# A change to a kernel

A Trainium2 kernel in Tile for eight cores. Each change is traced through the code before it is run; then its result is given, and at the end why.

## The inputs

From the reference program:

~~~python
kernel_name = 'mk_decoder_postln_d1_seqx_r4_7a6ce6'
~~~

The reference program's inputs, by name, type and shape, before any split over the cores:

~~~text
x: bfloat16 [4, 512, 256]
ctx_1024: bfloat16 [4, 512, 256]
L0_attn_Wq: bfloat16 [256, 256]
L0_attn_bq: bfloat16 [256]
L0_attn_Wk: bfloat16 [256, 256]
L0_attn_bk: bfloat16 [256]
L0_attn_Wv: bfloat16 [256, 256]
L0_attn_bv: bfloat16 [256]
L0_attn_Wo: bfloat16 [256, 256]
L0_attn_bo: bfloat16 [256]
L0_xattn_Wq: bfloat16 [256, 256]
L0_xattn_bq: bfloat16 [256]
L0_xattn_Wk: bfloat16 [256, 256]
L0_xattn_bk: bfloat16 [256]
L0_xattn_Wv: bfloat16 [256, 256]
L0_xattn_bv: bfloat16 [256]
L0_xattn_Wo: bfloat16 [256, 256]
L0_xattn_bo: bfloat16 [256]
L0_ffn_gate_w: bfloat16 [256, 8]
L0_ffn_gate_b: bfloat16 [8]
L0_ffn_w1: bfloat16 [8, 256, 1024]
L0_ffn_b1: bfloat16 [8, 1024]
L0_ffn_w2: bfloat16 [8, 1024, 256]
L0_ffn_b2: bfloat16 [8, 256]
L0_ffn_ws1: bfloat16 [256, 1024]
L0_ffn_bs1: bfloat16 [1024]
L0_ffn_ws2: bfloat16 [1024, 256]
L0_ffn_bs2: bfloat16 [256]
~~~

## The kernel

This version passes the check below.

~~~python
import ml_dtypes
import numpy as np
from contextlib import ExitStack
import concourse.bass as bass
from concourse import mybir
from concourse.masks import make_identity
from concourse.libnrt import PhysicalAddress, get_dma_mask_from_physical, logical_to_physical_core_id
F32 = mybir.dt.float32
BF = mybir.dt.bfloat16
U32 = mybir.dt.uint32
AF = mybir.ActivationFunctionType
ALU = mybir.AluOpType
AX = mybir.AxisListType
PE = mybir.EngineType.PE
ACT = mybir.EngineType.Activation
SP = mybir.EngineType.SP
DVE = mybir.EngineType.DVE
POOL = mybir.EngineType.Pool
NEG = -1e30
LIMIT = 8 * 128 + 7.0
def input_shard_spec():
    return {
        "x": (("core_a", "core_b"), None, None),
        "ctx_1024": (("core_a", "core_b"), None, None),
    }
def _const_bf():
    k = np.arange(128)[:, None]
    q = np.arange(128)[None, :]
    utri = (k <= q).astype(np.float32)
    ones = np.ones((128, 128), np.float32)
    iota = np.tile(np.arange(1, 129, dtype=np.float32)[None, :], (128, 1))
    iota8 = np.tile(np.arange(8, dtype=np.float32)[None, :], (128, 1))
    even = ((np.arange(128) // 16) % 2 == 0).astype(np.float32)[:, None]
    slot = np.arange(1, 129, dtype=np.float32)[:, None]
    return np.concatenate([utri, ones, iota, iota8, even, 1.0 - even, slot], axis=1).astype(ml_dtypes.bfloat16)
def _const_mask():
    m = np.zeros((2, 128, 4, 256), np.float32)
    p = np.arange(128)
    for h in range(2):
        for t in range(2):
            qpos = ((3 - t) if h else t) * 128 + p
            for kb in range(4):
                kpos = kb * 128 + p
                m[h, :, kb, t * 128:(t + 1) * 128] = np.where(kpos[:, None] > qpos[None, :], NEG, 0.0)
    return m.reshape(2, 128, 1024).astype(ml_dtypes.bfloat16)
def kernel(tc, ins, outs):
    nc = tc.nc
    out = outs[0]
    V, S, T, G, P = nc.vector, nc.scalar, nc.tensor, nc.gpsimd, nc.sync
    cb_d = nc.inline_tensor(_const_bf(), name="cbf")
    cm_d = nc.inline_tensor(_const_mask(), name="cmask")
    with ExitStack() as es:
        sb = es.enter_context(tc.sbuf_pool(name="sb", bufs=1))
        wk = es.enter_context(tc.sbuf_pool(name="wk", bufs=2))
        order = ExitStack()
        es.enter_context(order)
        order.enter_context(tc.manual_schedule(engines={PE, ACT, SP}))
        dve_order = ExitStack()
        es.enter_context(dve_order)
        pools = ExitStack()
        cur = {}
        def phase(name, n_big, n_sm):
            pools.close()
            cur["p"] = pools.enter_context(tc.psum_pool(name=name, bufs=1, reuse_waits="tile"))
            cur["n"] = (n_big, n_sm)
        def sm(name, dt=F32):
            return cur["p"].tile([128, 512 if dt is F32 else 1024], dt, name=name, tag="sm", bufs=cur["n"][1])
        def big(name):
            return cur["p"].tile([128, 2, 512], F32, name=name, tag="big", bufs=cur["n"][0])
        phase("psA", 0, 8)
        x = ins["x"]
        ctx = ins["ctx_1024"]
        def wview(key):
            return ins[key].rearrange("(c p) n -> p c n", p=128)
        def wtile(nm):
            return sb.tile([128, 2, 256], BF, name=nm)
        zz = sb.tile([128, 512], BF, name="zz")
        V.memset(zz[:], 0.0)
        orow = sb.tile([128, 520], BF, name="orow")
        V.memset(orow[:], 0.0)
        b2 = sb.tile([128, 256], BF, name="b2")
        V.memset(b2[:], 0.0)
        Cbz = sb.tile([128, 2, 128], BF, name="Cbz")
        V.memset(Cbz[:], 0.0)
        V.memset(Cbz[:, :, 16:17], 1.0)
        def warm(n, w=512, tile=None):
            pz = sm("pz") if tile is None else tile
            for _ in range(n):
                T.matmul(pz[:, 0:w], lhsT=zz[:, 0:128], rhs=zz[:, 0:w], start=True, stop=True, skip_group_check=True)
        for i in range(3):
            warm(2)
        warm(1, 256)
        xs = sb.tile([128, 4, 256], BF, name="xs")
        ident = sb.tile([128, 128], BF, name="ident")
        for h, eng in enumerate((P, S)):
            eng.dma_start(out=xs[:, 2 * h:2 * h + 2], in_=x[0, h * 256:(h + 1) * 256, :].rearrange("(t p) n -> p t n", p=128))
        wk1, wq1, wv1, wo1 = wtile("wk1"), wtile("wq1"), wtile("wv1"), wtile("wo1")
        S.dma_start(out=wq1[:], in_=wview("L0_attn_Wq"))
        S.dma_start(out=wk1[:], in_=wview("L0_attn_Wk"))
        S.preload_act_table_set("natural_log_exp_and_others")
        brow1 = [sb.tile([n, 128], BF, name=f"brow1_{n}") for n in (4, 2)]
        def brow_load(i):
            key = ("L0_attn_bk", "L0_attn_bq", "L0_attn_bv")[i]
            dst = brow1[1][:, :] if i == 2 else brow1[0][2 * i:2 * i + 2, :]
            P.dma_start(out=dst, in_=ins[key].rearrange("(a b) -> a b", b=128))
        brow_load(1)
        brow_load(0)
        h_t = T.partition_id() % 2
        h_g = G.partition_id() % 2
        mask = sb.tile([128, 4, 256], BF, name="mask")
        G.dma_start(out=mask[:], in_=cm_d[bass.ds(h_g, 1), :, :].rearrange("a p (k n) -> (a p) k n", k=4))
        make_identity(nc, ident[:])
        P.dma_start(out=wv1[:], in_=wview("L0_attn_Wv"))
        brow_load(2)
        P.dma_start(out=wo1[:], in_=wview("L0_attn_Wo"))
        cs = sb.tile([128, 4, 256], BF, name="cs")
        P.dma_start(out=cs[:], in_=ctx[0, :, :].rearrange("(t p) n -> p t n", p=128))
        cb = sb.tile([128, 395], BF, name="cb")
        utri = cb[:, 0:128]
        ones = cb[:, 128:256]
        iota = cb[:, 256:384]
        iota8 = cb[:, 384:392]
        xw = sb.tile([128, 4, 2, 256], BF, name="xw")
        for i, key in enumerate(("L0_xattn_Wk", "L0_xattn_Wv", "L0_xattn_Wq", "L0_xattn_Wo")):
            P.dma_start(out=xw[:, i], in_=wview(key))
            if i == 1:
                P.dma_start(out=cb[:], in_=cb_d[:, :])
        brow2 = sb.tile([76, 128], BF, name="brow2")
        r = 0
        brofs = {}
        for key, n in (("L0_xattn_bk", 2), ("L0_xattn_bq", 2), ("L0_ffn_bs1", 8)):
            G.dma_start(out=brow2[r:r + n, :], in_=ins[key].rearrange("(a b) -> a b", b=128))
            brofs[key] = r
            r += n
        G.dma_start(out=brow2[r:r + 64, :], in_=ins["L0_ffn_b1"].rearrange("e (a b) -> (e a) b", b=128))
        brofs["L0_ffn_b1"] = r
        nb2 = r + 64
        xo = sb.tile([128, 2, 256], BF, name="xo")
        for t in range(2):
            G.dma_start(out=xo[:, t, :], in_=x[0, bass.ds(h_g * ((3 - 2 * t) * 128) + t * 128, 128), :])
        bo_b = sb.tile([128, 256], BF, name="bo_b")
        G.dma_start(out=bo_b[:], in_=ins["L0_attn_bo"].rearrange("(a n) -> a n", a=1).to_broadcast([128, 256]))
        for i, key in enumerate(("L0_xattn_bv", "L0_xattn_bo", "L0_ffn_gate_b")):
            n = 8 if i == 2 else 256
            G.dma_start(out=orow[0:1, i * 256:i * 256 + n], in_=ins[key].rearrange("(a b) -> a b", a=1))
        G.dma_start(out=b2[16:17, :], in_=ins["L0_ffn_bs2"].rearrange("(a b) -> a b", a=1))
        gw = sb.tile([128, 2, 8], BF, name="gw")
        P.dma_start(out=gw[:], in_=wview("L0_ffn_gate_w"))
        P.dma_start(out=b2[0:8, :], in_=ins["L0_ffn_b2"][:, :])
        ws1 = sb.tile([128, 2, 1024], BF, name="ws1")
        ws2 = sb.tile([128, 8, 256], BF, name="ws2")
        w1a = sb.tile([128, 8, 2, 1024], BF, name="w1a")
        w2a = sb.tile([128, 8, 8, 256], BF, name="w2a")
        w1 = [w1a[:, e] for e in range(8)]
        w2 = [w2a[:, e] for e in range(8)]
        def moe_weight_loads(after):
            V.tensor_copy(out=ws1[0:1, 0, 0:1], in_=after)
            P.dma_start(out=ws1[:], in_=wview("L0_ffn_ws1"))
            P.dma_start(out=ws2[:], in_=ins["L0_ffn_ws2"].rearrange("(m p) n -> p m n", p=128))
            for e2 in range(3):
                expert_weight_loads(e2)
        def expert_weight_loads(e2):
            pair = slice(2 * e2, 2 * e2 + 2)
            P.dma_start(out=w1a[:, pair], in_=ins["L0_ffn_w1"][pair].rearrange("e (c p) n -> p e c n", p=128))
            P.dma_start(out=w2a[:, pair], in_=ins["L0_ffn_w2"][pair].rearrange("e (m p) n -> p e m n", p=128))
        eps = sb.tile([128, 1], F32, name="eps")
        V.memset(eps[:], 1e-5)
        recv = sb.tile([128, 2, 2, 4, 256], BF, name="recv")
        V.memset(recv[:], 0.0)
        VE = sb.tile([128, 4, 257], BF, name="VE")
        V.memset(VE[:, :, 256:257], 1.0)
        V2 = sb.tile([128, 3, 16, 17], BF, name="V2")
        V.memset(V2[:, :, :, 16:17], 1.0)
        eo = sb.tile([128, 3], F32, name="eo")
        xob = sb.tile([128, 2, 256], F32, name="xob")
        G.tensor_tensor(out=xob[:], in0=xo[:], in1=bo_b[:].unsqueeze(1).to_broadcast([128, 2, 256]), op=ALU.add)
        xT = sb.tile([128, 2, 512], BF, name="xT")
        for h in range(2):
            pts = [sm("pt_x", BF)] * 2 if h == 0 else [sm("pt_x", BF) for c in range(2)]
            for c in range(2):
                for t in range(2):
                    o = c * 256 + t * 128
                    T.transpose(pts[c][:, o:o + 128], xs[:, 2 * h + t, c * 128:(c + 1) * 128], ident[:])
            dst = xT[:, :, h * 256:(h + 1) * 256]
            if h == 0:
                V.tensor_copy(out=dst, in_=pts[0][:, 0:512].rearrange("p (c n) -> p c n", c=2))
            else:
                V.tensor_copy(out=dst[:, 0], in_=pts[0][:, 0:256])
                S.copy(out=dst[:, 1], in_=pts[1][:, 256:512])
        bcol1 = sb.tile([128, 6], F32, name="bcol1")
        def bias_columns(i):
            pt = sm("pt_b1", BF)
            n = 4 - 2 * i
            T.transpose(pt[:, 0:n], brow1[i][:, :], ident[0:n, 0:n])
            V.tensor_copy(out=bcol1[:, 4 * i:4 * i + n], in_=pt[:, 0:n])
        bias_columns(0)
        KT = sb.tile([128, 2, 512], BF, name="KT")
        QT = sb.tile([128, 2, 256], BF, name="QT")
        VT = sb.tile([128, 2, 512], BF, name="VT")
        def project_k(h):
            pks = [sm("pk") for m in range(2)]
            cols = slice(h * 256, (h + 1) * 256)
            for m in range(2):
                for c in range(2):
                    T.matmul(pks[m][:, 0:256], lhsT=wk1[:, c, m * 128:(m + 1) * 128], rhs=xT[:, c, cols],
                             start=c == 0, stop=c == 1)
            V.tensor_scalar(out=KT[:, 0, cols], in0=pks[0][:, 0:256], scalar1=bcol1[:, 0:1], scalar2=None, op0=ALU.add)
            S.activation(out=KT[:, 1, cols], in_=pks[1][:, 0:256], func=AF.Identity, bias=bcol1[:, 1:2])
        def project_v(m):
            pk = sm("pv")
            for c in range(2):
                T.matmul(pk[:], lhsT=wv1[:, c, m * 128:(m + 1) * 128], rhs=xT[:, c, :], start=c == 0, stop=c == 1)
            if m == 0:
                V.tensor_scalar(out=VT[:, 0, :], in0=pk[:], scalar1=bcol1[:, 4:5], scalar2=None, op0=ALU.add)
            else:
                S.activation(out=VT[:, 1, :], in_=pk[:], func=AF.Identity, bias=bcol1[:, 5:6])
        def blk(t):
            return h_t * ((3 - 2 * t) * 128) + t * 128
        for m in range(2):
            pq = sm("pq")
            for t in range(2):
                for c in range(2):
                    T.matmul(pq[:, t * 128:(t + 1) * 128], lhsT=wq1[:, c, m * 128:(m + 1) * 128],
                             rhs=xT[:, c, bass.ds(blk(t), 128)], start=c == 0, stop=c == 1)
            if m == 0:
                V.tensor_scalar(out=QT[:, 0, :], in0=pq[:, 0:256], scalar1=bcol1[:, 2:3], scalar2=None, op0=ALU.add)
            else:
                S.activation(out=QT[:, 1, :], in_=pq[:, 0:256], func=AF.Identity, bias=bcol1[:, 3:4])
        project_k(0)
        bias_columns(1)
        project_k(1)
        PT = sb.tile([128, 4, 256], BF, name="PT")
        for kb in range(4):
            if kb % 2 == 0:
                project_v(kb // 2)
                sc = sm("sc")
            o = sc[:, (kb % 2) * 256:(kb % 2) * 256 + 256]
            for m in range(2):
                T.matmul(o, lhsT=KT[:, m, kb * 128:(kb + 1) * 128], rhs=QT[:, m, :], start=m == 0, stop=False)
            T.matmul(o, lhsT=ident[:], rhs=mask[:, kb, :], start=False, stop=True)
            if kb % 2:
                S.activation(out=PT[:, kb - 1:kb + 1, :].rearrange("p k n -> p (k n)"), in_=sc[:], func=AF.Exp,
                             scale=1.0 / 16)
        cT = sb.tile([128, 2, 384], BF, name="cT")
        xwT = sb.tile([128, 4, 2, 256], BF, name="xwT")
        K2 = [sb.tile([128, 2, 384], BF, name=f"K2_{par}") for par in range(2)]
        bcol = sb.tile([128, nb2], F32, name="bcol")
        def bc(key, i):
            o = brofs[key] + i
            return bcol[:, o:o + 1]
        def xw_transpose(i, eng, later=False):
            pt = sm("pt_w", BF)
            for ec in range(2):
                for fc in range(2):
                    o = ec * 256 + fc * 128
                    T.transpose(pt[:, o:o + 128], xw[:, i, fc, ec * 128:(ec + 1) * 128], ident[:])
            def evac():
                (V.tensor_copy if eng is V else S.copy)(out=xwT[:, i].rearrange("p c n -> p (c n)"), in_=pt[:, 0:512])
            if later:
                return evac
            evac()
        for t in range(4):
            pv = sm("pv2")
            for m in range(2):
                T.matmul(pv[:, 0:256], lhsT=VT[:, m, t * 128:(t + 1) * 128], rhs=wo1[:, m, :], start=m == 0, stop=m == 1)
            (S.copy if t % 2 else V.tensor_copy)(out=VE[:, t, 0:256], in_=pv[:, 0:256])
        for c in range(2):
            pt = sm("pt_c", BF)
            for t in range(3):
                T.transpose(pt[:, t * 128:(t + 1) * 128],
                            cs[:].rearrange("p t n -> p (t n)")[:, bass.ds(2 * blk(t) + c * 128, 128)], ident[:])
            V.tensor_copy(out=cT[:, c, :], in_=pt[:, 0:384])
        def ln_moments(xin, pfx):
            st = wk.tile([128, 6], F32, name="st", tag=f"st{pfx}")
            V.bn_stats(out=st[:], in_=xin)
            mv = wk.tile([128, 2], F32, name="mv", tag=f"mv{pfx}")
            V.bn_aggr(out=mv[:], in_=st[:])
            return mv
        def ln_rstd(mv, pfx):
            ln = wk.tile([128, 1], F32, name="ln", tag=f"ln{pfx}")
            S.activation(out=ln[:], in_=mv[:, 1:2], func=AF.Ln, bias=eps[:])
            rs = wk.tile([128, 1], F32, name="rs", tag=f"rs{pfx}")
            S.activation(out=rs[:], in_=ln[:], func=AF.Exp, scale=-0.5)
            return rs
        def ln_stats(xin, pfx):
            mv = ln_moments(xin, pfx)
            return mv, ln_rstd(mv, pfx)
        def ln_apply(eng, o, xin, mv, rs):
            eng.tensor_scalar(out=o, in0=xin, scalar1=mv[:, 0:1], scalar2=rs[:], op0=ALU.subtract, op1=ALU.mult)
        x1f = sb.tile([128, 2, 256], F32, name="x1f")
        x1l = sb.tile([128, 2, 256], BF, name="x1l")
        x1b = sb.tile([128, 2, 256], BF, name="x1b")
        rsum = sb.tile([128, 66], F32, name="rsum")
        def self_pv(probs):
            po = sm("po")
            for k in range(4):
                T.matmul(po[:, 0:257], lhsT=probs(k), rhs=VE[:, k, :], start=k == 0, stop=k == 3)
            return po
        def self_norm(q, po, ri, eng):
            xp, mv = self_moments([po], [ri], [q])[0]
            self_apply(q, xp, mv, ln_rstd(mv, "a"), eng)
        def self_moments(po, ri, qs):
            n = range(len(po))
            xp = [wk.tile([128, 256], F32, name="xp") for i in n]
            st = [wk.tile([128, 6], F32, name="st", tag="sta") for i in n]
            mv = [wk.tile([128, 2], F32, name="mv", tag="mva") for i in n]
            def recip(i):
                V.reciprocal(out=ri[i], in_=po[i][:, 256:257])
            recip(0)
            for i, q in zip(n, qs):
                V.scalar_tensor_tensor(out=xp[i][:], in0=po[i][:, 0:256], scalar=ri[i], in1=xob[:, q, :], op0=ALU.mult,
                                       op1=ALU.add)
                if i:
                    V.bn_aggr(out=mv[i - 1][:], in_=st[i - 1][:])
                if i + 1 < len(po):
                    recip(i + 1)
                V.bn_stats(out=st[i][:], in_=xp[i][:])
            V.bn_aggr(out=mv[-1][:], in_=st[-1][:])
            return list(zip(xp, mv))
        def self_apply(q, xp, mv, rs, eng):
            ln_apply(V, x1b[:, q, :], xp[:], mv, rs)
            ln_apply(eng, x1f[:, q, :], xp[:], mv, rs)
            eng.tensor_tensor(out=x1l[:, q, :], in0=x1f[:, q, :], in1=x1b[:, q, :], op=ALU.subtract)
        def k2_proj(m):
            pk = sm("pk2")
            for c in range(2):
                T.matmul(pk[:, 0:384], lhsT=xwT[:, 0, c, m * 128:(m + 1) * 128], rhs=cT[:, c, :], start=c == 0, stop=c == 1)
            return pk
        def k2_evac(m, pk, pars=range(2)):
            for par in pars:
                S.activation(out=K2[par][:, m, :], in_=pk[:, 0:384], func=AF.Identity, scale=eo[:, par:par + 1],
                             bias=bkeo[:, 2 * par + m:2 * par + m + 1])
        dve_order.enter_context(tc.manual_schedule(engines={DVE}))
        pt = sm("pt_b", BF)
        T.transpose(pt[:, 0:nb2], brow2[:, :], ident[0:nb2, 0:nb2])
        V.tensor_copy(out=bcol[:], in_=pt[:, 0:nb2])
        V.tensor_copy(out=eo[:], in_=cb[:, 392:395])
        xw_transpose(0, S)
        assert brofs["L0_xattn_bk"] == 0
        pos = [self_pv(lambda k, q=q: PT[:, k, q * 128:(q + 1) * 128]) for q in range(2)]
        xw_transpose(1, S)
        xw_transpose(2, S)
        pk2 = [k2_proj(0), k2_proj(1)]
        xw3_evac = xw_transpose(3, V, later=True)
        xm = self_moments(pos, [rsum[:, 64 + q:65 + q] for q in range(2)], range(2))
        bkeo = sb.tile([128, 4], F32, name="bkeo")
        for par in range(2):
            V.tensor_scalar(out=bkeo[:, 2 * par:2 * par + 2], in0=bcol[:, 0:2], scalar1=eo[:, par:par + 1], scalar2=None,
                            op0=ALU.mult)
        moe_weight_loads(bcol[0:1, 0:1])
        xw3_evac()
        rs1 = [ln_rstd(mv, "a") for _, mv in xm]
        for q in range(2):
            self_apply(q, *xm[q], rs1[q], G)
        k2_evac(0, pk2[0])
        pv3 = [sm("pv3"), sm("pv3")]
        def v2_proj(t):
            o = pv3[t // 2][:, (t % 2) * 256:(t % 2) * 256 + 256]
            for c in range(2):
                T.matmul(o, lhsT=cT[:, c, t * 128:(t + 1) * 128], rhs=xwT[:, 1, c, :], start=c == 0, stop=False)
            T.matmul(o, lhsT=ones, rhs=orow[:, 0:256], start=False, stop=True)
        v2_proj(0)
        v2_proj(1)
        v2_proj(2)
        S.copy(out=V2[:, 0:2, :, 0:16], in_=pv3[0][:].rearrange("p (t h d) -> p t h d", d=16, t=2))
        k2_evac(1, pk2[1], [0])
        def transpose256(src, name, pool=sb, fill=None):
            dst = pool.tile([128, 2, 256], BF, name=name)
            for t in range(2):
                pt = sm("pt_" + name, BF)
                for c in range(2):
                    T.transpose(pt[:, c * 128:(c + 1) * 128], src[:, t, c * 128:(c + 1) * 128], ident[:])
                V.tensor_copy(out=dst[:, :, t * 128:(t + 1) * 128], in_=pt[:, 0:256].rearrange("p (c n) -> p c n", c=2))
                if fill is not None:
                    warm(1, 256, fill)
            return dst
        Q2 = [sb.tile([128, 256], BF, name=f"Q2_{m}") for m in range(2)]
        def project_q2(x1T):
            for m in range(2):
                pq = sm("pq2")
                for c in range(2):
                    T.matmul(pq[:, 0:256], lhsT=xwT[:, 2, c, m * 128:(m + 1) * 128], rhs=x1T[:, c, :], start=c == 0, stop=c == 1)
                if m == 0:
                    V.tensor_scalar(out=Q2[m][:], in0=pq[:, 0:256], scalar1=bc("L0_xattn_bq", m), scalar2=None, op0=ALU.add)
                else:
                    S.activation(out=Q2[m][:], in_=pq[:, 0:256], func=AF.Identity, bias=bc("L0_xattn_bq", m))
        x1T = transpose256(x1b, "x1T")
        V.tensor_copy(out=V2[:, 2, :, 0:16], in_=pv3[1][:, 0:256].rearrange("p (h d) -> p h d", d=16))
        project_q2(x1T)
        V.tensor_scalar(out=K2[1][:, 1, :], in0=pk2[1][:, 0:384], scalar1=bc("L0_xattn_bk", 1), scalar2=eo[:, 1:2],
                        op0=ALU.add, op1=ALU.mult)
        dve_order.close()
        phase("psB", 2, 2)
        units = []
        for c in range(2):
            units += [("own", c, par, gp) for par in range(2) for gp in range(2)]
            if c == 0:
                units += [("nbr", 0, 0, gp) for gp in range(2)]
        pps = {}
        AC = {}
        def scores(u):
            kind, c, par, gp = units[u]
            s2 = big("sc2")
            if kind == "own":
                for gi in range(2):
                    g = gp * 2 + gi
                    rows = slice(32 * g, 32 * g + 32)
                    for kb in range(2):
                        T.matmul(s2[:, gi, kb * 256:(kb + 1) * 256], lhsT=K2[par][rows, c, kb * 128:(kb + 1) * 128],
                                 rhs=Q2[c][rows, :], start=True, stop=True, tile_position=(32 * g, 0))
                pp = wk.tile([128, 2, 2, 256], BF, name="pp", tag="pp", bufs=4)
                S.activation(out=pp[:].rearrange("p a b n -> p a (b n)"), in_=s2[:], func=AF.Exp, scale=0.25)
            else:
                for gi in range(2):
                    g = gp * 2 + gi
                    rows = slice(32 * g, 32 * g + 32)
                    for c2 in range(2):
                        for pa in range(2):
                            o = (c2 * 2 + pa) * 128
                            T.matmul(s2[:, gi, o:o + 128], lhsT=K2[pa][rows, c2, 256:384], rhs=Q2[c2][rows, 128:256],
                                     start=True, stop=True, tile_position=(32 * g, 0))
                pp = wk.tile([128, 2, 2, 2, 128], BF, name="pn", tag="pn", bufs=2)
                S.activation(out=pp[:].rearrange("p g c a n -> p g (c a n)"), in_=s2[:], func=AF.Exp, scale=0.25)
            pps[u] = pp
        def pv_unit(u, c=None):
            kind, cu, par, gp = units[u]
            c = cu if c is None else c
            pp = pps[u]
            if (c, 0) not in AC:
                for q in range(2):
                    AC[c, q] = [sm("AC")[:, 0:272].rearrange("p (a h d) -> p a h d", a=2, h=8), True]
            def mm(q, a, hh, lhsT, kb, last):
                t = AC[c, q]
                T.matmul(t[0][:, a, hh, :], lhsT=lhsT, rhs=V2[:, kb, c * 8 + hh, :], start=t[1], stop=last, skip_group_check=True)
                t[1] = False
            if kind == "own":
                for q in range(2):
                    for gi in range(2):
                        hh = (gp * 2 + gi) * 2 + par
                        for kb in range(2):
                            w = pp[:, gi, kb, q * 128:(q + 1) * 128]
                            if kb == q:
                                mm(q, 0, hh, w, kb, True)
                            mm(q, 1, hh, w, kb, kb == 1 and q == 0)
            else:
                for gi in range(2):
                    for pa in range(2):
                        mm(1, 1, (gp * 2 + gi) * 2 + pa, pp[:, gi, c, pa, :], 2, True)
        tO = sb.tile([128, 2, 2, 2, 128], BF, name="tO")
        def sums(c, q):
            i = 16 * (2 * c + q)
            V.reciprocal(out=rsum[:, i:i + 16].rearrange("p (a h) -> p a h", a=2), in_=AC[c, q][0][:, :, :, 16])
        def combine(c, q):
            t = AC[c, q][0]
            i = 16 * (2 * c + q)
            rr = rsum[:, i:i + 16].rearrange("p (a h) -> p a h", a=2)
            V.tensor_tensor(out=tO[:, q, c].rearrange("p a (h d) -> p a h d", d=16), in0=t[:, :, :, 0:16],
                            in1=rr.unsqueeze(3).to_broadcast([128, 2, 8, 16]), op=ALU.mult)
        OT = sb.tile([128, 2, 2, 128], BF, name="OT")
        po2 = [cur["p"].tile([128, 512], F32, name="po2", tag=f"po2_{q}", bufs=1) for q in range(2)]
        def out_transpose(c, q, eng):
            o = po2[q][:, 256 + c * 128:256 + (c + 1) * 128]
            for a in range(2):
                T.matmul(o, lhsT=tO[:, q, c, a, :], rhs=ident[:], start=False, stop=a == 1, skip_group_check=True)
            (S.copy if eng is S else V.tensor_copy)(out=OT[:, q, c, :], in_=o)
        def out_mm(q, lhsT, rhs, start=False, stop=False):
            T.matmul(po2[q][:, 0:256], lhsT=lhsT, rhs=rhs, start=start, stop=stop, skip_group_check=True)
        def out_proj(c, q):
            out_mm(q, OT[:, q, c, :], xwT[:, 3, c, :], stop=c == 1)
        for u in range(2):
            scores(u)
        for q in range(2):
            out_mm(q, ident[:], x1b[:, q, :], start=True)
            out_mm(q, ones, orow[:, 256:512])
        extra = {}
        for q in range(2):
            out_mm(q, ident[:], x1l[:, q, :])
        extra[7] = lambda: [out_transpose(0, q, V) for q in range(2)]
        extra[9] = lambda: [out_proj(0, q) for q in range(2)]
        for u in range(len(units)):
            kind, c, par, gp = units[u]
            if u + 2 < len(units):
                scores(u + 2)
            pv_unit(u)
            if u in (6, 7):
                pv_unit(u - 2, 1)
            if u in extra:
                extra[u]()
            if u in (3, 5):
                sums(0, u // 4)
                combine(0, u // 4)
        x2b = sb.tile([128, 2, 256], BF, name="x2b")
        dve_order.enter_context(tc.manual_schedule(engines={DVE}))
        pz2 = big("pz2")[:, 0, :]
        warm(1, 512, pz2)
        for q in range(2):
            sums(1, q)
        for q in range(2):
            combine(1, q)
            out_transpose(1, q, S)
        for q in range(2):
            out_proj(1, q)
        warm(4, 512, pz2)
        sts = [ln_moments(po2[q][:, 0:256], "b") for q in range(2)]
        sts = [(mv, ln_rstd(mv, "b")) for mv in sts]
        for q in range(2):
            ln_apply(V, x2b[:, q, :], po2[q][:, 0:256], *sts[q])
        S.preload_act_table_set("gelu_and_others")
        def gate(x2T_, pool, eng, mid=None):
            pg = sm("pg")
            for t in range(2):
                o = pg[:, t * 8:(t + 1) * 8]
                for c in range(2):
                    T.matmul(o, lhsT=x2T_[:, c, t * 128:(t + 1) * 128], rhs=gw[:, c, :], start=c == 0, stop=False)
                T.matmul(o, lhsT=ones, rhs=orow[:, 512:520], start=False, stop=True)
            lg = pool.tile([128, 2, 8], F32, name="lg")
            V.tensor_copy(out=lg[:].rearrange("p t e -> p (t e)"), in_=pg[:, 0:16])
            mx = pool.tile([128, 2, 8], F32, name="mx")
            ix = pool.tile([128, 2, 8], U32, name="ix")
            for t in range(2):
                V.max(out=mx[:, t, :], in_=lg[:, t, :])
            for t in range(2):
                V.max_index(out=ix[:, t, :], in_max=mx[:, t, :], in_values=lg[:, t, :])
            oh = pool.tile([128, 2, 2, 8], F32, name="oh")
            for t in range(2):
                V.tensor_tensor(out=oh[:, t], in0=iota8.unsqueeze(1).to_broadcast([128, 2, 8]),
                                in1=ix[:, t, 0:2].unsqueeze(2).to_broadcast([128, 2, 8]), op=ALU.is_equal)
            Mb = pool.tile([128, 2, 8], BF, name="Mb")
            V.tensor_tensor(out=Mb[:], in0=oh[:, :, 0, :], in1=oh[:, :, 1, :], op=ALU.add)
            df = pool.tile([128, 2], F32, name="df")
            eng.tensor_tensor(out=df[:], in0=mx[:, :, 0], in1=mx[:, :, 1], op=ALU.subtract)
            if mid is not None:
                mid()
            th = pool.tile([128, 2], F32, name="th")
            S.activation(out=th[:], in_=df[:], func=AF.Tanh, scale=0.5)
            wt = pool.tile([128, 2, 2], F32, name="wt")
            eng.tensor_scalar(out=wt[:, :, 0], in0=th[:], scalar1=0.5, scalar2=0.5, op0=ALU.mult, op1=ALU.add)
            eng.tensor_scalar(out=wt[:, :, 1], in0=th[:], scalar1=-0.5, scalar2=0.5, op0=ALU.mult, op1=ALU.add)
            ohw = pool.tile([128, 2, 2, 8], F32, name="ohw")
            for t in range(2):
                eng.tensor_tensor(out=ohw[:, t], in0=oh[:, t], in1=wt[:, t, :].unsqueeze(2).to_broadcast([128, 2, 8]), op=ALU.mult)
            Cf = pool.tile([128, 2, 8], F32, name="Cf")
            eng.tensor_tensor(out=Cf[:], in0=ohw[:, :, 0, :], in1=ohw[:, :, 1, :], op=ALU.add)
            eng.tensor_copy(out=Cbz[:, :, 0:8], in_=Cf[:])
            return Mb, Cf
        hs = sb.tile([128, 8, 256], BF, name="hs")
        def shared1(half, bks=range(2)):
            for bk in bks:
                ph = sm("phs")
                for mi in range(2):
                    m = 4 * half + 2 * bk + mi
                    for c in range(2):
                        T.matmul(ph[:, mi * 256:(mi + 1) * 256], lhsT=ws1[:, c, m * 128:(m + 1) * 128], rhs=x2T[:, c, :],
                                 start=c == 0, stop=c == 1)
                for mi in range(2):
                    m = 4 * half + 2 * bk + mi
                    S.activation(out=hs[:, m, :], in_=ph[:, mi * 256:(mi + 1) * 256], func=AF.Gelu,
                                 bias=bc("L0_ffn_bs1", m))
        x2T = transpose256(x2b, "x2T", fill=pz2)
        def enter_moe():
            phase("psC", 0, 5)
            shared1(0)
        Mb, Cf = gate(x2T, sb, G, enter_moe)
        yac = [cur["p"].tile([128, 512], F32, name=f"yac{t}") for t in range(2)]
        ptb = cur["p"].tile([128, 512], F32, name="ptb")
        yacc = [yac[t][:, 0:256] for t in range(2)]
        dve_order.close()
        shared1(1, [0])
        pp_ = sm("ppos")
        T.matmul(pp_[:, 0:16], lhsT=utri, rhs=Mb[:].rearrange("p t e -> p (t e)"), start=True, stop=False)
        T.matmul(pp_[:, 8:16], lhsT=ones, rhs=Mb[:, 0, :], start=False, stop=True)
        rcl = sb.tile([128, 66], F32, name="rcl")
        G.tensor_scalar(out=rcl[:], in0=rsum[:], scalar1=1e-30, scalar2=1e20, op0=ALU.max, op1=ALU.min)
        rbad = sb.tile([128, 66], BF, name="rbad")
        V.tensor_tensor(out=rbad[:], in0=rcl[:], in1=rsum[:], op=ALU.not_equal)
        T.matmul(pp_[0:1, 32:98], lhsT=ones[:, 0:1], rhs=rbad[:], start=True, stop=True)
        for t in range(2):
            T.matmul(pp_[0:1, 128:136], lhsT=ones[:, 0:1], rhs=Mb[:, t, :], start=t == 0, stop=t == 1)
        shared1(1, [1])
        vpos = sb.tile([128, 16], F32, name="vpos")
        V.tensor_tensor(out=vpos[:], in0=pp_[:, 0:16], in1=Mb[:].rearrange("p t e -> p (t e)"), op=ALU.mult)
        Pe = sb.tile([128, 8, 2, 128], BF, name="Pe")
        def one_hot(e):
            for t in range(2):
                V.tensor_scalar(out=Pe[:, e, t, :], in0=iota, scalar1=vpos[:, t * 8 + e:t * 8 + e + 1], scalar2=None,
                                op0=ALU.is_equal)
        one_hot(0)
        V.tensor_copy(out=Cbz[:, :, 8:16], in_=vpos[:].rearrange("p (t e) -> p t e", t=2))
        flf = sb.tile([1, 16], F32, name="flf")
        V.memset(flf[:], 0.0)
        keys = sb.tile([1, 8], F32, name="keys")
        kmx = sb.tile([1, 8], F32, name="kmx")
        kix = sb.tile([1, 8], U32, name="kix")
        fl = sb.tile([1, 16], mybir.dt.int32, name="fl")
        def flags():
            V.scalar_tensor_tensor(out=keys[:], in0=pp_[0:1, 128:136], scalar=8.0, in1=iota8[0:1, :], op0=ALU.mult, op1=ALU.add)
            V.tensor_reduce(out=flf[:, 1:2], in_=pp_[0:1, 32:98], op=ALU.add, axis=AX.X)
            V.max(out=kmx[:], in_=keys[:])
            V.max_index(out=kix[:], in_max=kmx[:], in_values=keys[:])
            V.tensor_copy(out=flf[:, 2:5], in_=kmx[:, 0:3])
            V.tensor_copy(out=flf[:, 5:8], in_=kix[:, 0:3])
            V.tensor_scalar(out=flf[:, 0:1], in0=kmx[:, 1:2], scalar1=LIMIT, scalar2=0.0, op0=ALU.subtract, op1=ALU.max)
            V.tensor_tensor(out=flf[:, 0:1], in0=flf[:, 0:1], in1=flf[:, 1:2], op=ALU.add)
            V.tensor_copy(out=fl[:], in_=flf[:])
        def shared2(t, ms):
            for m in ms:
                T.matmul(yacc[t], lhsT=hs[:, m, t * 128:(t + 1) * 128], rhs=ws2[:, m, :], start=m == 0,
                         stop=False, skip_group_check=True)
        shared2(0, range(4))
        CT = sb.tile([128, 2, 128], BF, name="CT")
        every = sb.tile([128, 16, 256], BF, name="every")
        dram = es.enter_context(tc.tile_pool(name="dram", bufs=1, space=bass.MemoryType.DRAM))
        lists = dram.tile([16, 256], BF, name="lists")
        XT, hT, PTe, Y = {}, {}, {}, {}
        hot = {(e, t): Pe[:, e, t, :] for e in range(8) for t in range(2)}
        def dispatch(e, Pe=hot):
            pgx = sm("pgx")
            for c in range(2):
                for t in range(2):
                    T.matmul(pgx[:, c * 128:(c + 1) * 128], lhsT=x2b[:, t, c * 128:(c + 1) * 128], rhs=Pe[e, t],
                             start=t == 0, stop=t == 1)
            XT[e] = wk.tile([128, 2, 128], BF, name="XT", tag="XT", bufs=2)
            V.tensor_copy(out=XT[e][:].rearrange("p c n -> p (c n)"), in_=pgx[:, 0:256])
        def combine_weights(e):
            PTe[e] = wk.tile([128, 256], BF, name="PTe", tag="PTe", bufs=9)
            V.scalar_tensor_tensor(out=PTe[e][:], in0=every[:, 8 + e, :], scalar=eo[:, 2:3], in1=every[:, e, :],
                                   op0=ALU.is_equal, op1=ALU.mult)
        def combine_weights_x(pw):
            o = ptb[:, 0:256]
            for t in range(2):
                T.matmul(o[:, t * 128:(t + 1) * 128], lhsT=pw[t], rhs=ident[:], start=True, stop=True)
            PTe["x"] = wk.tile([128, 256], BF, name="PTe", tag="PTe", bufs=9)
            V.tensor_copy(out=PTe["x"][:], in_=o)
        def bias1(e, m):
            return bc("L0_ffn_b1", e * 8 + m)
        def first(e, bias1=bias1, w1=w1):
            hT[e] = wk.tile([128, 8, 128], BF, name="hT", tag="hT", bufs=2)
            for bk in range(2):
                phe = sm("phe")
                for mi in range(4):
                    m = 4 * bk + mi
                    for c in range(2):
                        T.matmul(phe[:, mi * 128:(mi + 1) * 128], lhsT=w1[e][:, c, m * 128:(m + 1) * 128], rhs=XT[e][:, c, :],
                                 start=c == 0, stop=c == 1)
                for mi in range(4):
                    m = 4 * bk + mi
                    S.activation(out=hT[e][:, m, :], in_=phe[:, mi * 128:(mi + 1) * 128], func=AF.Gelu,
                                 bias=bias1(e, m))
        def second(e, w2=w2):
            py = sm("py")
            for m in range(8):
                T.matmul(py[:, 0:256], lhsT=hT[e][:, m, :], rhs=w2[e][:, m, :], start=m == 0, stop=m == 7)
            if e != 7:
                Y[e] = wk.tile([128, 256], BF, name="Y", tag="Y", bufs=8)
            V.tensor_copy(out=Y[e][:], in_=py[:, 0:256])
        def scatter(*es, ts=range(2)):
            for t in ts:
                for e in es:
                    T.matmul(yacc[t], lhsT=PTe[e][:, t * 128:(t + 1) * 128], rhs=Y[e][:], start=False, stop=e in (7, "x"),
                             skip_group_check=True)
        def prepare(i, pool):
            ei = nc.values_load(fl[0:1, 5 + i:6 + i], engines=(PE, DVE), min_val=0, max_val=7)
            vx = pool.tile([128, 2], F32, name="vx")
            V.tensor_scalar(out=vx[:].unsqueeze(2), in0=vpos[:].rearrange("p (t e) -> p t e", t=2)[:, :, bass.ds(ei, 1)],
                            scalar1=128.0, scalar2=None, op0=ALU.subtract)
            cx = pool.tile([128, 2], F32, name="cx")
            V.tensor_copy(out=cx[:].unsqueeze(2), in_=Cf[:, :, bass.ds(ei, 1)])
            bx = pool.tile([128, 8], F32, name="bx")
            V.tensor_copy(out=bx[:], in_=bcol[:, bass.ds(ei * 8 + brofs["L0_ffn_b1"], 8)])
            px = pool.tile([128, 2, 2, 128], BF, name="px")
            for t in range(2):
                V.tensor_scalar(out=px[:, 0, t, :], in0=iota, scalar1=vx[:, t:t + 1], scalar2=None, op0=ALU.is_equal)
                V.tensor_scalar(out=px[:, 1, t, :], in0=iota, scalar1=vx[:, t:t + 1], scalar2=cx[:, t:t + 1],
                                op0=ALU.is_equal, op1=ALU.mult)
            return ei, bx, px
        def more_slots(item, between=lambda: None):
            ei, bx, px = item
            dispatch("x", {("x", t): px[:, 0, t, :] for t in range(2)})
            first("x", lambda e, m: bx[:, m:m + 1], {"x": w1a[:, bass.ds(ei, 1)].rearrange("p e c n -> p (e c) n")})
            combine_weights_x([px[:, 1, t, :] for t in range(2)])
            between()
            second("x", {"x": w2a[:, bass.ds(ei, 1)].rearrange("p e m n -> p (e m) n")})
            scatter("x")
        def rest(t):
            T.matmul(yacc[t], lhsT=ident[:], rhs=x2b[:, t, :], start=False, stop=False, skip_group_check=True)
            T.matmul(yacc[t], lhsT=CT[:, t, :], rhs=b2[:], start=False, stop=False, skip_group_check=True)
        dispatch(0)
        one_hot(1)
        shared2(0, range(4, 7))
        dispatch(1)
        shared2(0, range(7, 8))
        pc = sm("pcT", BF)
        for t in range(2):
            T.transpose(pc[:, t * 128:(t + 1) * 128], Cbz[:, t, :], ident[:])
        V.tensor_copy(out=CT[:].rearrange("p t n -> p (t n)"), in_=pc[:, 0:256])
        P.dma_start(out=lists[:, :], in_=CT[0:16].rearrange("p t n -> p (t n)"))
        P.dma_start(out=every[:], in_=lists[:, :].rearrange("(a e) n -> a e n", a=1).to_broadcast([128, 16, 256]))
        expert_weight_loads(3)
        for e in range(8):
            first(e)
            if 0 < e < 7:
                dispatch(e + 1)
            if e + 2 < 8:
                one_hot(e + 2)
            if e == 1:
                flags()
            combine_weights(e)
            if e == 0:
                rest(0)
            if e == 4:
                scatter(0, 1, 2, ts=[0])
            if e >= 5:
                scatter(e - 2, ts=[0])
            if e >= 1:
                second(e - 1)
            if e == 3:
                flag = nc.values_load(fl[0:1, 0:1], engines=(PE, ACT, DVE))
                top = nc.values_load(fl[0:1, 2:3], engines=(PE, ACT, DVE))
            if e == 4:
                item = prepare(0, sb)
        Y[7] = sb.tile([128, 256], BF, name="Y7")
        def last():
            second(7)
            shared2(1, range(4))
            scatter(6, 7, ts=[0])
        with tc.If(top > int(LIMIT)) as over:
            more_slots(item, last)
        with over.Else():
            last()
        shared2(1, range(4, 8))
        rest(1)
        scatter(*range(8), ts=[1])
        S.preload_act_table_set("natural_log_exp_and_others")
        def safe_path():
            for q in range(2):
                s = sm("s_self")
                for m in range(2):
                    T.matmul(s[:], lhsT=QT[:, m, q * 128:(q + 1) * 128], rhs=KT[:, m, :], start=m == 0, stop=False)
                for kb in range(4):
                    T.matmul(s[:, kb * 128:(kb + 1) * 128], lhsT=mask[:, kb, q * 128:(q + 1) * 128], rhs=ident[:],
                             start=False, stop=kb == 3)
                mxs = slow.tile([128, 1], F32, name="mxs")
                V.tensor_reduce(out=mxs[:], in_=s[:], op=ALU.max, axis=AX.X)
                nms = slow.tile([128, 1], F32, name="nms")
                V.tensor_scalar(out=nms[:], in0=mxs[:], scalar1=-1.0 / 16, scalar2=None, op0=ALU.mult)
                p = slow.tile([128, 512], BF, name="p_self")
                S.activation(out=p[:], in_=s[:], func=AF.Exp, bias=nms[:], scale=1.0 / 16)
                pt = sm("pt_self", BF)
                for kb in range(4):
                    T.transpose(pt[:, kb * 128:(kb + 1) * 128], p[:, kb * 128:(kb + 1) * 128], ident[:])
                pT = slow.tile([128, 4, 128], BF, name="pT_self")
                V.tensor_copy(out=pT[:].rearrange("p k n -> p (k n)"), in_=pt[:, 0:512])
                ri = slow.tile([128, 1], F32, name="ri_self")
                self_norm(q, self_pv(lambda k: pT[:, k, :]), ri[:], V)
            project_q2(transpose256(x1b, "x1T_s", slow))
            Os = slow.tile([128, 2, 256], BF, name="Os")
            for q in range(2):
                nk = 2 + q
                for hd in range(16):
                    c, hh = divmod(hd, 8)
                    g, par = divmod(hh, 2)
                    rows = slice(32 * g, 32 * g + 32)
                    s = sm("s_x")
                    T.matmul(s[:, 0:nk * 128], lhsT=Q2[c][rows, q * 128:(q + 1) * 128], rhs=K2[par][rows, c, 0:nk * 128],
                             start=True, stop=True, tile_position=(32 * g, 0))
                    views = [s[:, q * 128:(q + 1) * 128], s[:, 0:nk * 128]]
                    mx2 = slow.tile([128, 2], F32, name="mx2")
                    nm2 = slow.tile([128, 2], F32, name="nm2")
                    l2 = slow.tile([128, 2], F32, name="l2")
                    pr = [slow.tile([128, 128], F32, name="p_own"), slow.tile([128, 384], F32, name="p_win")]
                    prv = [pr[0][:], pr[1][:, 0:nk * 128]]
                    for a in range(2):
                        V.tensor_reduce(out=mx2[:, a:a + 1], in_=views[a], op=ALU.max, axis=AX.X)
                    V.tensor_scalar(out=nm2[:], in0=mx2[:], scalar1=-0.25, scalar2=None, op0=ALU.mult)
                    for a in range(2):
                        S.activation(out=prv[a], in_=views[a], func=AF.Exp, bias=nm2[:, a:a + 1], scale=0.25)
                        V.tensor_reduce(out=l2[:, a:a + 1], in_=prv[a], op=ALU.add, axis=AX.X)
                    V.reciprocal(out=l2[:], in_=l2[:])
                    V.tensor_scalar(out=prv[1], in0=prv[1], scalar1=l2[:, 1:2], scalar2=None, op0=ALU.mult)
                    own = pr[1][:, q * 128:(q + 1) * 128]
                    V.scalar_tensor_tensor(out=own, in0=prv[0], scalar=l2[:, 0:1], in1=own, op0=ALU.mult, op1=ALU.add)
                    w = slow.tile([128, 384], BF, name="w_x")
                    V.tensor_copy(out=w[:, 0:nk * 128], in_=prv[1])
                    pt = sm("pt_x2", BF)
                    for kb in range(nk):
                        T.transpose(pt[:, kb * 128:(kb + 1) * 128], w[:, kb * 128:(kb + 1) * 128], ident[:])
                    wT = slow.tile([128, 384], BF, name="wT_x")
                    V.tensor_copy(out=wT[:, 0:nk * 128], in_=pt[:, 0:nk * 128])
                    po = sm("po_x")
                    for kb in range(nk):
                        T.matmul(po[:, 0:16], lhsT=wT[:, kb * 128:(kb + 1) * 128], rhs=V2[:, kb, hd, 0:16], start=kb == 0,
                                 stop=kb == nk - 1)
                    V.tensor_copy(out=Os[:, q, hd * 16:(hd + 1) * 16], in_=po[:, 0:16])
            OsT = transpose256(Os, "OsT", slow)
            acc = slow.tile([128, 2, 256], F32, name="acc")
            for q in range(2):
                po = sm("po_s")[:, 0:256]
                for c in range(2):
                    T.matmul(po, lhsT=OsT[:, c, q * 128:(q + 1) * 128], rhs=xwT[:, 3, c, :], start=c == 0, stop=False)
                for xr in (x1b, x1l):
                    T.matmul(po, lhsT=ident[:], rhs=xr[:, q, :], start=False, stop=False)
                T.matmul(po, lhsT=ones, rhs=orow[:, 256:512], start=False, stop=True)
                mv, rs = ln_stats(po, "b")
                ln_apply(V, x2b[:, q, :], po, mv, rs)
                ln_apply(V, acc[:, q, :], po, mv, rs)
            xT2 = transpose256(x2b, "x2T_s", slow)
            _, Cs = gate(xT2, slow, V)
            hsl = slow.tile([128, 8, 256], BF, name="hsl")
            CTs = slow.tile([128, 2, 128], BF, name="CTs")
            for t in range(2):
                pc = sm("pcT_s", BF)
                T.transpose(pc[:, 0:128], Cbz[:, t, :], ident[:])
                V.tensor_copy(out=CTs[:, t, :], in_=pc[:, 0:128])
            for e in range(9):
                wa, wb, bias = (ws1, ws2, ("L0_ffn_bs1", 0)) if e == 8 else (w1[e], w2[e], ("L0_ffn_b1", 8 * e))
                for m in range(8):
                    ph = sm("ph_s")
                    for c in range(2):
                        T.matmul(ph[:, 0:256], lhsT=wa[:, c, m * 128:(m + 1) * 128], rhs=xT2[:, c, :], start=c == 0,
                                 stop=c == 1)
                    S.activation(out=hsl[:, m, :], in_=ph[:, 0:256], func=AF.Gelu, bias=bc(bias[0], bias[1] + m))
                for t in range(2):
                    py = sm("py_s")[:, 0:256]
                    for m in range(8):
                        T.matmul(py, lhsT=hsl[:, m, t * 128:(t + 1) * 128], rhs=wb[:, m, :], start=m == 0,
                                 stop=m == 7 and e < 8)
                    if e == 8:
                        T.matmul(py, lhsT=CTs[:, t, :], rhs=b2[:], start=False, stop=True)
                        V.tensor_tensor(out=acc[:, t, :], in0=py, in1=acc[:, t, :], op=ALU.add)
                    else:
                        V.scalar_tensor_tensor(out=acc[:, t, :], in0=py, scalar=Cs[:, t, e:e + 1], in1=acc[:, t, :],
                                               op0=ALU.mult, op1=ALU.add)
            for t in range(2):
                V.tensor_copy(out=yacc[t], in_=acc[:, t, :])
        mine = [sb.tile([128, 256], BF, name=f"mine{t}") for t in range(2)]
        def final_norm():
            st = [wk.tile([128, 6], F32, name="st", tag="stc") for t in range(2)]
            mv = [wk.tile([128, 2], F32, name="mv", tag="mvc") for t in range(2)]
            ln = [wk.tile([128, 1], F32, name="ln", tag="lnc") for t in range(2)]
            rs = [wk.tile([128, 1], F32, name="rs", tag="rsc") for t in range(2)]
            for t in range(2):
                V.bn_stats(out=st[t][:], in_=yacc[t])
                V.bn_aggr(out=mv[t][:], in_=st[t][:])
                S.activation(out=ln[t][:], in_=mv[t][:, 1:2], func=AF.Ln, bias=eps[:])
                S.activation(out=rs[t][:], in_=ln[t][:], func=AF.Exp, scale=-0.5)
                ln_apply(V, mine[t][:], yacc[t], mv[t], rs[t])
        dve_order.enter_context(tc.manual_schedule(engines={DVE}))
        slow = es.enter_context(tc.sbuf_pool(name="slow", bufs=1))
        with tc.If(flag > 0, preferred_fallthrough_block=False) as rare:
            unsafe = nc.values_load(fl[0:1, 1:2], engines=(PE, ACT, DVE))
            with tc.If(unsafe > 0) as br:
                safe_path()
            with br.Else():
                for i in (1, 2):
                    key = nc.values_load(fl[0:1, 2 + i:3 + i], engines=(PE, ACT, DVE))
                    with tc.If(key > int(LIMIT)):
                        more_slots(prepare(i, slow))
            S.preload_act_table_set("natural_log_exp_and_others")
            final_norm()
        with rare.Else():
            final_norm()
        dve_order.close()
        order.close()
        with tc.collective(replica_groups=[list(range(8))], shared_outs=[recv[:]], sems=2) as cc:
            for arm in tc.SwitchCoreId([POOL]):
                rank = arm.logical % 8
                def phys(r):
                    return logical_to_physical_core_id(arm.logical - rank + r, arm.node_id_4, trn_type="TRN2")
                to = phys(0)
                pa = PhysicalAddress.from_phys(to, node_id=arm.node_id_4)
                for t in range(2):
                    cc.remote_dma(recv[:, t, rank % 2, rank // 2, :], mine[t][:], remote_sem=cc.sems[t], pid=pa.pnc,
                                  routing_id=pa.rid, dma_engine_mask=get_dma_mask_from_physical(arm.pa.phys, to))
                if rank == 0:
                    total = sum(get_dma_mask_from_physical(phys(r), to).bit_count() for r in range(8))
                    for t in range(2):
                        cc.wait_inc(cc.sems[t], total, acquire=[recv[:, t]])
        ov = out.rearrange("b (k p) n -> k p b n", p=128)
        for t in range(2):
            for h in range(2):
                k = t if h == 0 else 3 - t
                P.dma_start(out=ov[k], in_=recv[:, t, h])
        pools.close()
~~~

## The check

Each version is built for the chip and then run in the instruction-level simulator with its race detector on. The run must end, and the outputs must be finite and agree with the reference within bounds. A version can fail by a data race, a semaphore race, a deadlock, NaN or inf, wrong values, a read of memory that it has not written, or a refusal by the build. The simulator fills memory that was never written with NaN and refuses most reads of bytes that still belong to an earlier tile. Tile gives a tile its slot at its first write; tiles of one tag take their slots in the order in which the code first writes them, while other ready work may be reordered; a deadlock over slots is found when the kernel is built.

## Change 1, to the kernel above

~~~diff
--- before.py
+++ after.py
@@ -686,18 +686,23 @@
             T.matmul(yacc[t], lhsT=CT[:, t, :], rhs=b2[:], start=False, stop=False, skip_group_check=True)
         dispatch(0)
         one_hot(1)
-        shared2(0, range(4, 7))
+        shared2(0, [4])
         dispatch(1)
-        shared2(0, range(7, 8))
-        pc = sm("pcT", BF)
-        for t in range(2):
-            T.transpose(pc[:, t * 128:(t + 1) * 128], Cbz[:, t, :], ident[:])
-        V.tensor_copy(out=CT[:].rearrange("p t n -> p (t n)"), in_=pc[:, 0:256])
-        P.dma_start(out=lists[:, :], in_=CT[0:16].rearrange("p t n -> p (t n)"))
-        P.dma_start(out=every[:], in_=lists[:, :].rearrange("(a e) n -> a e n", a=1).to_broadcast([128, 16, 256]))
-        expert_weight_loads(3)
+        shared2(0, [5, 6])
+        def exchange_lists():
+            pc = sm("pcT", BF)
+            for t in range(2):
+                T.transpose(pc[:, t * 128:(t + 1) * 128], Cbz[:, t, :], ident[:])
+            V.tensor_copy(out=CT[:].rearrange("p t n -> p (t n)"), in_=pc[:, 0:256])
+            P.dma_start(out=lists[:, :], in_=CT[0:16].rearrange("p t n -> p (t n)"))
+            P.dma_start(out=every[:], in_=lists[:, :].rearrange("(a e) n -> a e n", a=1).to_broadcast([128, 16, 256]))
+            expert_weight_loads(3)
         for e in range(8):
             first(e)
+            if e == 0:
+                shared2(0, [7])
+                exchange_lists()
+                rest(0)
             if 0 < e < 7:
                 dispatch(e + 1)
             if e + 2 < 8:
@@ -705,8 +710,6 @@
             if e == 1:
                 flags()
             combine_weights(e)
-            if e == 0:
-                rest(0)
             if e == 4:
                 scatter(0, 1, 2, ts=[0])
             if e >= 5:
~~~

### Trace

1. Hunks, in order.
 - `shared2(0, range(4, 7))` becomes `shared2(0, [4])`, and `shared2(0, range(7, 8))` after `dispatch(1)` becomes `shared2(0, [5, 6])`. These touch PSUM tile yac0, hs and ws2.
 - The pcT transposes, CT copy, two list DMAs and `expert_weight_loads(3)` become the body of `exchange_lists()`. This touches tag "sm", CT, DRAM `lists`, `every`, and w1a/w2a pair 6:8.
 - At e == 0, after `first(0)`, come `shared2(0, [7])`, `exchange_lists()` and `rest(0)`.
 - The old `rest(0)` after `combine_weights(e)` is removed.

2. Is each shared term added to yac0 exactly once? The unchanged call `shared2(0, range(4))` gives m = 0..3. The new calls give 4, then 5 and 6, then 7, so 0..7 appear once each. `start=m == 0` is true only at m = 0, the first matmul into that bank, and every later one has start=False. `ms` is only iterated, so a list serves as well as a range. The set and its order are those of the old code.

3. Are the hs columns ready? hs 0..3 come from `shared1(0)`, 4 and 5 from `shared1(1, [0])`, 6 and 7 from `shared1(1, [1])`. All three calls are traced before `dispatch(0)`, so each matmul has a traced ACT writer that Tile makes it wait for. Closed.

4. Does anything break the open accumulation in yac0? The PSUM page of the Trainium skill states that `first_mm` clears the bits of the whole 2 KiB bank over the quadrants written, so another group's `first_mm` in the same bank and quadrants would be harmful while this accumulation is open. The 16 `first(0)` matmuls now falling between m = 6 and m = 7 start groups only in "sm" banks. The pcT transposes also clear only their own bank. yac0's partial sum survives.

5. Does `rest(0)` still precede the scatters and follow the start? PE is under `manual_schedule(engines={PE, ACT, SP})`, still open, so its order is code order: `first(0)`, m = 7, two transposes, `rest(0)`, then e = 1. The first scatter into yac0 is `scatter(0, 1, 2, ts=[0])` at e == 4. `rest(0)` is called once, and `rest(1)` is still called after the If. Nothing is doubled or lost.

6. Does `rest(0)` read CT before it is written? It reads `CT[:, 0, :]`. `exchange_lists()` is called on the line before and contains the `V.tensor_copy(out=CT...)`, the traced writer. PE stalls for that copy, which needs the two transposes earlier on PE. No circle. CT, `lists` and `every` are outer names that the function only uses; it does not rebind them. `pc` and the loop's `t` become local, and no later line reads that outer `pc` or a leftover `t` before setting it.

7. Are all bytes of Cbz set before the moved transposes? It is memset to 0.0, column 16 to 1.0, columns 0:8 by G in `gate`, and 8:16 by `V.tensor_copy(out=Cbz[:, :, 8:16], ...)` after `one_hot(0)`. All are traced earlier than e == 0. The later rewrite, by `gate(xT2, slow, V)` in the safe path, is after. Closed.

8. `combine_weights(0)` reads `every[:, 8]` and `every[:, 0]`. In trip e = 0 the code order is first, exchange, one_hot(2), combine_weights, so the broadcasting DMA is its recorded writer. The DMA page of the Trainium skill warns that two DMAs on one queue are not ordered by that queue. The read of `lists` depends on the write through the DRAM tile, and Tile generates that wait, as it does between CT's copy and the first DMA. Trips 1..7 read later rows of the same tile.

9. SP's code order remains lists, every, pair 6:8 loads; the prior SP work is pairs 0..2. Pair 6:8 is first read by `first(6)`, PE code far after the load is traced. The loads wait for nothing that `first(6)` produces. They may land later, but a semaphore wait covers that.

10. Can the new "sm" order deadlock? Old first writes: pgx0, pgx1, pcT, phe0a, phe0b. New: pgx0, pgx1, phe0a, phe0b, pcT, then phe1a, phe1b and pgx2 at e = 1. pp_ ("ppos") stays live until `flags()` at e == 1, so at worst four slots circulate.
 - After phs D, pgx0, pgx1, phe0a and phe0b take slots as the phs tiles are released by ACT's shared Gelus, which precede the first(0) Gelus in ACT order.
 - pcT needs one more slot: pgx0's, released by the XT[0] copy, whose producer precedes `first(0)` on PE.
 - phe1a needs pgx1's or a phe0 slot, released by the XT[1] copy or the first(0) Gelus, neither of which depends on e = 1 work.
 Four circulating slots suffice.

11. Suspicion: if slots were handed out strictly in rotation, phe0b would be the fifth tile after ppos and would take its slot, needing `flags()`. Could `flags()` be stuck behind the CT copy, which now needs PE past phe0b? DVE is not in manual order here: `dve_order.close()` stands before `shared1(1, [0])` and it is reopened only after `final_norm` is defined. The flags ops read pp_, iota8 and flf, all produced earlier on PE or DVE, so they are ready and may be placed ahead of the blocked CT copy. Besides, Tile allocates from a free pool. Either way no circle forms.

12. Other tags: XT has bufs=2. XT[2] is written after `first(1)` and needs only XT[0]'s readers in `first(0)` to end. hT[2] needs `second(0)`, issued at e = 1, before `first(2)`. PTe has 9 buffers for 8 plus "x", and Y is untouched. None of these orders moved.

13. PSUM conflicts: the CT copy reads pcT's bank while PE may be blocked at CT in `rest(0)` or writing yac0, a different bank. phe0a and phe0b are read by ACT in their own banks, and PE reuses one only after the tile's release. The transposes write 2-byte elements at unit step, 128 wide, an even count on 4-byte starts, as the PSUM page requires. No pair collides.

14. Weighing: no fault found. The riskiest access is `rest(0)` reading CT, closed by the CT copy traced in `exchange_lists()` directly before it. The riskiest ordering is the pcT slot behind the phe tiles, closed by the XT[0] copy and by DVE being free to reorder. The sums into yac0 have the same terms in the same order. The forecast is that the version passes.

Verdict before the run: it passes the check (chance of passing: 94 in 100).

### Result

The version passed the check.

## Why change 1 passed

A near version read memory that it had not written, or went out of bounds:

~~~text
concourse.bass_interp.WorkerFailure: Worker process crashed during simulation: 1 (exit code 1), 2 (exit code 1), 3 (exit code 1), 4 (exit code 1), 5 (exit code 1), 6 (exit code 1), 7 (exit code 1), 8 (exit code 1)
Worker 1 raised RuntimeError: Attempt to read data for sbuf tensor every_798 (id: 108) accessed memory that's uninitialized
(The other workers' errors are in this exception's `raised`, and on stderr.)
~~~

From that version to this one:

~~~diff
--- before.py
+++ after.py
@@ -700,4 +700,8 @@
         for e in range(8):
             first(e)
+            if e == 0:
+                shared2(0, [7])
+                exchange_lists()
+                rest(0)
             if 0 < e < 7:
                 dispatch(e + 1)
@@ -707,8 +711,4 @@
                 flags()
             combine_weights(e)
-            if e == 0:
-                shared2(0, [7])
-                exchange_lists()
-                rest(0)
             if e == 4:
                 scatter(0, 1, 2, ts=[0])
~~~

The easiest break is trace order around `every`. `combine_weights(e)` reads `every[:, 8 + e, :]` and `every[:, e, :]`; the only writer is the broadcasting DMA inside `exchange_lists()`. Tile derives its waits from the accesses traced so far, so a read traced before its writer gets no wait on it.

Here the block `if e == 0: shared2(0, [7]); exchange_lists(); rest(0)` stands before `combine_weights(e)`. At e == 0 the DMA into `every` is therefore already recorded, and the DVE read waits for it. The near version had the same block after `combine_weights(e)`. There `combine_weights(0)` was traced first, with nothing written to `every`, and the message names that tensor: "sbuf tensor every_798 (id: 108) accessed memory that's uninitialized". The rule comes from the message together with the order in the code. In the kernel before the change, `exchange_lists`' body stood before the loop, which protected the same read.

`rest(0)` is safe likewise: the CT copy in `exchange_lists()` is traced on the line before it. Its place before `scatter(0, 1, 2, ts=[0])` keeps it in the open yac0 accumulation, and `shared2` still adds m = 0 to 7 once each.

On a chip. No chip run of this version is shown, and a pass in the simulator leaves that open.

The trace in hindsight. The forecast was right. Step 8 decided it: within trip 0 the exchange precedes `combine_weights(0)`, so the DMA is the recorded writer of `every`; the near version's message confirms that this order matters. Step 10 holds: at e == 1 `first(1)` writes phe1a and phe1b, `dispatch(2)` then writes pgx2, and py0 follows from `second(0)` after `flags()`; with ppos held, four slots circulate, 5 less 1. The pass settles the doubt about slots in steps 10 and 11, since a deadlock would be found at the build. Step 11's "Tile allocates from a free pool" does not rest on the kernel's printed lines, but the reordering of DVE stands without it. Step 11 is false in one detail: `iota8` is not produced on PE or DVE, it is a slice of `cb`, which `P.dma_start(out=cb[:], in_=cb_d[:, :])` loads; `gate` has already read it on DVE by then, so the flags ops are still not held by the CT copy.

To carry over. When a block that writes a tile is moved into a loop, check that in the first trip it is traced before every reader of the bytes that it writes, here `combine_weights(0)` for `every` and `rest(0)` for CT.
